# Masked cross-attention followed by a top-2 mixture-of-experts feed-forward layer

A Trainium2 kernel in raw Bass, and a series of changes to it. Each change is traced through the code, then its result is given.

Each engine runs its own hand-written queue inside `nc.Block()`, and named semaphores alone order the queues against each other. `over_batches` walks the B batches in a skewed pipeline: SP loads `x`, context and weight pieces, DVE and pool normalize, PE transposes and multiplies, and ACT copies out of PSUM and takes the exponential. A sort by matrix products with one-hot rows (`hot_row`, `hot_val`, `ps_inv`) then assigns tokens to NBLK blocks of 128 slots. `over_blocks` walks these blocks: pool gathers rows, PE does the gate, up and down products, and pool adds the result into `out` by an indirect DMA. Float32 operands are split into high and low parts (`w_hi`, `w_lo`, `hid_hi`, `hid_lo`), and most block buffers have two slots chosen by `u % 2` or `v % 2`.

## The inputs

The reference program's inputs, by name, type and shape:

~~~text
x: float32 [16, 128, 512]
ctx_2048: float32 [16, 128, 512]
mask_BxS2_bk0: bool [16, 128]
L0_ffn_w_gate_router: float32 [8, 512]
L0_ffn_w_gate_proj: float32 [8, 192, 512]
L0_ffn_w_up_proj: float32 [8, 192, 512]
L0_ffn_w_down_proj: float32 [8, 512, 192]
~~~

## The kernel

This version passes the check below. Parts that the changes do not touch are left out, as marked.

~~~python
from contextlib import ExitStack
import concourse.bass as bass
from concourse import mybir
ALU = mybir.AluOpType
ACT = mybir.ActivationFunctionType
AX = mybir.AxisListType
F32 = mybir.dt.float32
F32R = mybir.dt.float32r
F16 = mybir.dt.float16
BF16 = mybir.dt.bfloat16
I32 = mybir.dt.int32
U32 = mybir.dt.uint32
P = 128
EPS = 1e-5
TOP_K = 2
MASKED = -1e30
LOWEST = -3e38
def xattn_moe_kernel(nc, x, ctx_tokens, mask, router_t, weights, out):
    B, S, D = x.shape
    E = router_t.shape[2]
    KD = D // P
    F = 192
    FB = F - P
    T = B * S
    NBLK = (TOP_K * T + E * (P - 1)) // P
    NA = TOP_K * B
    WGU = KD * 2 * F
    WA0 = E * WGU
    WCH = (WA0 + E * D) // B
    WBCH = E * D // B
    SCALE = float(D) ** -0.5
    CHUNK = 8
    VALUES = 5
    assert S == P and FB == P // 2 and E * B == P and WCH + WBCH == weights.shape[2]
    xn2_rows = nc.dram_tensor("xn2_rows", (T + P, D), F32).ap()
    with ExitStack() as ctx:
        def sem(name):
            return ctx.enter_context(nc.semaphore(name))
        def sb(name, shape, dt, scope=ctx):
            return scope.enter_context(nc.sbuf_tensor(name, shape, dt))
        def ps(name, shape, dt, scope=ctx):
            return scope.enter_context(nc.psum_tensor(name, shape, dt))
        w_hi = sb("w_hi", [P, WA0 + E * D], F32R)
        w_lo = sb("w_lo", [P, WA0 + E * D], F32R)
        w_rest = sb("w_rest", [P, E * D], F32R)
        x1 = sb("x1", [P, B, D], F32)
        ident = sb("ident", [P, P], F32)
# ... lines 48 to 65 left out
        with ExitStack() as a:
# ... lines 67 to 79 left out
            w_stage = sb("w_stage", [P, 2, WCH + WBCH], F32, a)
            bn_a = sb("bn_a", [P, 2, 6], F32, a)
            bn_b = sb("bn_b", [P, 6], F32, a)
            mv1 = sb("mv1", [P, 2, 2], F32, a)
            mv2 = sb("mv2", [P, 2, 2], F32, a)
            var1 = sb("var1", [P, 2], F32, a)
# ... lines 86 to 129 left out
        with ExitStack() as c:
# ... lines 131 to 136 left out
            hid = sb("hid", [P, 2, 2, P], F32, c)
            hid_hi = sb("hid_hi", [P, 2, 2, P], F32R, c)
            hid_lo = sb("hid_lo", [P, 2, 2, P], F32R, c)
            y = sb("y", [P, 2, D], F32, c)
# ... lines 141 to 173 left out
        bias_ready = sem("bias_ready")
        bn1_done = sem("bn1_done")
        mv1_done = sem("mv1_done")
        var1_done = sem("var1_done")
        rstd1_done = sem("rstd1_done")
# ... lines 179 to 192 left out
        x1_done = sem("x1_done")
        x1_stored = sem("x1_stored")
        zeros_made = sem("zeros_made")
        pads_stored = sem("pads_stored")
# ... lines 197 to 217 left out
        rows_done = sem("rows_done")
        hot_row_done = sem("hot_row_done")
        hot_blk_done = sem("hot_blk_done")
        inverted = sem("inverted")
# ... lines 222 to 233 left out
        h_hi = sem("h_hi")
        h_lo = sem("h_lo")
        down = sem("down")
        y_done = sem("y_done")
        idx_out_done = sem("idx_out_done")
        scattered = [sem(f"scattered{u}") for u in range(2)]
        waits_alone = sem("waits_alone")
        block = ctx.enter_context(nc.Block())
        def over_batches(eng, step, ahead, behind):
            rounds = (B - 4 - ahead) // 4
            for i in range(-ahead, 4):
                step(0, i)
            with eng.Fori(0, rounds) as r:
                for u in range(4, 8):
                    step(r, u)
            for i in range(4 + 4 * rounds, B + behind):
                step(0, i)
        def on(r, u, shift, n=B):
            return not isinstance(r, int) or 0 <= 4 * r + u + shift < n
        def over_blocks(eng, step, ahead, behind):
            rounds = (NBLK - 4 - ahead) // 2
            for i in range(-ahead, 4):
                step(0, i)
            with eng.Fori(0, rounds) as r:
                for u in range(4, 6):
                    step(r, u)
            for i in range(4 + 2 * rounds, NBLK + behind):
                step(0, i)
        def has(r, u, shift):
            return not isinstance(r, int) or 0 <= u + shift < NBLK
        def wait_alone(eng, signal, value):
            eng.wait_ge(signal, value)
            eng.sem_inc(waits_alone, 1)
        @block.sync
        def _(sp):
            def batch(r, u):
                i = 4 * r + u
                if on(r, u, 4):
                    if on(r, u, 0):
                        sp.wait_ge(bn1_done, i + 1)
                    sp.dma_start(x1[:, i + 4, :], x[i + 4]).then_inc(x_loaded[u % 4], 16)
                if on(r, u, 3):
                    if on(r, u, -1):
                        sp.wait_ge(read_out, i)
                    sp.dma_start(ctx_in[:, (u + 3) % 4, :], ctx_tokens[i + 3]).then_inc(ctx_loaded[(u + 3) % 4], 16)
                if isinstance(r, int) and u == -3:
                    sp.dma_start(mask_words[:, :, :], mask.partition_broadcast(P)).then_inc(mask_loaded, 16)
                    sp.dma_start(router_w[:, :, :], router_t).then_inc(router_loaded, 16)
                if on(r, u, 2):
                    if on(r, u, 0):
                        sp.wait_ge(w_hi_done, i + 1)
                        sp.wait_ge(w_lo_done, i + 1)
                        sp.wait_ge(rest_lo_done, i + 1)
                    sp.dma_start(w_stage[:, u % 2, :], weights[i + 2]).then_inc(w_loaded[u % 2], 16)
                if isinstance(r, int) and u == -1:
                    sp.wait_ge(zeros_made, 1)
                    sp.dma_start(xn2_rows[T:T + P, :], xn2[:, 1, :]).then_inc(pads_stored, 16)
                    sp.dma_start(out[T:T + P, :], xn2[:, 1, :]).then_inc(pads_stored, 16)
                if on(r, u, -2):
                    sp.wait_ge(xn2_done, i - 1)
                    sp.dma_start(xn2_rows[bass.ds((i - 2) * P, P), :],
                                 xn2[:, u % 2, :]).then_inc(xn2_stored[u % 2], 16)
            over_batches(sp, batch, 4, 2)
            sp.wait_ge(x1_done, B)
            for i in range(0, B, 4):
                sp.dma_start(out[i * P:(i + 4) * P, :].rearrange("(b p) d -> p b d", p=P),
                             x1[:, i:i + 4, :]).then_inc(x1_stored, 16)
            sp.wait_ge(x1_stored, 16 * (B // 4))
            sp.wait_ge(scattered[0], 16 * ((NBLK + 1) // 2))
            sp.wait_ge(scattered[1], 16 * (NBLK // 2))
        @block.gpsimd
        def _(pool):
# ... lines 306 to 308 left out
            g.memset(ident[:, :], 0.0).then_inc(const_made, 1)
            pool.wait_ge(const_made, 2)
            g.affine_select(out=ident[:, :], in_=ident[:, :], compare_op=ALU.not_equal, fill=1.0, base=0,
                            pattern=[[-1, P]], channel_multiplier=1).then_inc(const_made, 1)
            g.memset(xn2[:, 1, :], 0.0).then_inc(zeros_made, 1)
            def batch(r, u):
                i = 4 * r + u
                if on(r, u, 2):
                    pool.wait_ge(mv1_done, i + 3)
                    g.tensor_tensor(var1[:, u % 2:u % 2 + 1], mv1[:, u % 2, 1:2], eps_col[:, :], ALU.add).then_inc(var1_done, 1)
                    pool.wait_ge(var1_done, i + 3)
                    if on(r, u, 1):
                        pool.wait_ge(xn_done, i + 2)
                    g.tensor_tensor(rstd1[:, :], var1[:, u % 2:u % 2 + 1], minus_half[:, :], ALU.pow).then_inc(rstd1_done, 1)
                if on(r, u, 0):
                    pool.wait_ge(w_hi_done, i + 1)
                    lower(i, u, 0)
                if on(r, u, -2):
                    pool.wait_ge(mv2_done, i - 1)
                    g.tensor_tensor(var2[:, u % 2:u % 2 + 1], mv2[:, u % 2, 1:2], eps_col[:, :],
                                    ALU.add).then_inc(var2_done, 1)
                    pool.wait_ge(var2_done, i - 1)
                    if on(r, u, -3):
                        pool.wait_ge(xn2_done, i - 2)
                    g.tensor_tensor(rstd2[:, :], var2[:, u % 2:u % 2 + 1], minus_half[:, :], ALU.pow).then_inc(rstd2_done, 1)
                if on(r, u, 0):
                    lower(i, u, 1).then_inc(w_lo_done, 1)
            def lower(i, u, half):
                n = WCH // 2
                return g.tensor_tensor(w_lo[:, bass.ds(i * WCH + half * n, n)],
                                       w_stage[:, u % 2, half * n:(half + 1) * n],
                                       w_hi[:, bass.ds(i * WCH + half * n, n)].bitcast(F32), ALU.subtract)
            def sort_constants():
# ... lines 342 to 354 left out
                g.memset(before_expert[:, :, :], 1.0).then_inc(const_made, 1)
                pool.wait_ge(const_made, 11)
                g.affine_select(out=before_expert[:, :, :], in_=before_expert[:, :, :], compare_op=ALU.is_gt,
                                fill=0.0, base=0, pattern=[[1, E], [-1, E]],
                                channel_multiplier=0).then_inc(const_made, 1)
                g.affine_select(out=before_token[:, :], in_=ones16[:, :], compare_op=ALU.is_gt,
                                fill=0.0, base=0, pattern=[[1, P]],
                                channel_multiplier=-1).then_inc(const_made, 1)
                pool.wait_ge(batch_made, 1)
                g.affine_select(out=before_batch[:, :, :], in_=before_batch[:, :, :], compare_op=ALU.is_gt,
                                fill=0.0, base=0, pattern=[[E, B], [0, E]],
                                channel_multiplier=-1).then_inc(batch_made, 1)
            sort_constants()
            over_batches(pool, batch, 2, 3)
            def then(ins):
                ins.then_inc(split_step, 1)
                split[0] += 1
                pool.wait_ge(split_step, split[0])
            split = [0]
            pool.wait_ge(gate_done, 1)
            then(g.tensor_copy(values[:, 1, :], gate[:, :]))
            then(g.tensor_tensor(gate_rest[:, 0, :], gate[:, :], values[:, 1, :], ALU.subtract))
            then(g.tensor_copy(values[:, 2, :], gate_rest[:, 0, :]))
            then(g.tensor_tensor(gate_rest[:, 1, :], gate_rest[:, 0, :], values[:, 2, :], ALU.subtract))
            then(g.tensor_copy(values[:, 3, :], gate_rest[:, 1, :]))
            pool.wait_ge(hot_blk_done, 1)
            for first in range(0, NA, NA // 2):
                n = slice(first, first + NA // 2)
                for k in (3, 4):
                    hot = g.tensor_tensor(hot_val[:, n, k, :], hot_blk[:, n, :],
                                          values[:, k - 1, n].unsqueeze(2).to_broadcast([P, NA // 2, NBLK]),
                                          ALU.mult)
                hot.then_inc(hot_val_pool, 1)
            pool.wait_ge(slot_token_done, 1)
            pool.wait_ge(pads_stored, 32)
            pool.wait_ge(xn2_stored[0], 16 * (B // 2))
            pool.wait_ge(xn2_stored[1], 16 * (B // 2))
            def blocks(r, u):
                b = 2 * r + u
                if has(r, u, 3):
                    v = u + 3
                    if has(r, u, 1):
                        pool.wait_ge(gathered[v % 2], 16 * r + 16 * ((v - 2) // 2 + 1))
                        pool.wait_ge(g_turned, b + 2)
                    g.tensor_copy(idx[v % 2][:, :], slot_token[:, bass.ds(b + 3, 1)]).then_inc(idx_done, 1)
                    wait_alone(pool, idx_done, b + 4)
                    g.indirect_dma_start(out=xg[:, v % 2, :], out_offset=None, in_=xn2_rows[:, :],
                                         in_offset=bass.IndirectOffsetOnAxis(ap=idx[v % 2][:, 0:1], axis=0)
                                         ).then_inc(gathered[v % 2], 16)
                if has(r, u, -3):
                    v = u - 3
                    if has(r, u, -4):
                        pool.wait_ge(scattered[(v - 1) % 2], 16 * r + 16 * ((v - 1) // 2 + 1))
                    else:
                        pool.wait_ge(x1_stored, 16 * (B // 4))
                    g.tensor_copy(idx_out[v % 2][:, :], slot_token[:, bass.ds(b - 3, 1)]).then_inc(idx_out_done, 1)
                    pool.wait_ge(idx_out_done, b - 2)
                    wait_alone(pool, y_done, b - 2)
                    g.indirect_dma_start(out=out[:, :],
                                         out_offset=bass.IndirectOffsetOnAxis(ap=idx_out[v % 2][:, 0:1], axis=0),
                                         in_=y[:, v % 2, :], in_offset=None,
                                         compute_op=ALU.add).then_inc(scattered[v % 2], 16)
            over_blocks(pool, blocks, 3, 3)
        @block.tensor
        def _(pe):
            t = nc.tensor
            pe.wait_ge(const_made, 3)
            pe.wait_ge(router_loaded, 16)
            def batch(r, u):
                i = 4 * r + u
                if on(r, u, -1):
                    pe.wait_ge(exp_done, i)
                    if on(r, u, -2):
                        pe.wait_ge(pt_ready, i - 1)
                    t.transpose(ps_p[:, 0:P], probs[:, :], ident[:, :]).then_inc(p_turned, 1)
                if on(r, u, 0):
                    pe.wait_ge(xt_ready, i + 1)
                    pe.wait_ge(ct_ready, i + 1)
                    if on(r, u, -1):
                        pe.wait_ge(top_done, i)
                    for k in range(KD):
                        mm = t.matmul(ps_s[:, 0:P], xn_t[:, k, :], ctx_t[:, k, :],
                                      start=(k == 0), stop=(k == KD - 1))
                    mm.then_inc(scored, 1)
                if on(r, u, 1):
                    v = u + 1
                    pe.wait_ge(ctx_loaded[v % 4], 16 * r + 16 * (v // 4 + 1))
                    for k in range(KD):
                        mm = t.transpose(ps_c[:, k, :], ctx_in[:, v % 4, k * P:(k + 1) * P], ident[:, :])
                    mm.then_inc(c_turned, 1)
                    pe.wait_ge(xn_done, i + 2)
                    for k in range(KD):
                        mm = t.transpose(ps_x[:, k, :], xn[:, k * P:(k + 1) * P], ident[:, :])
                    mm.then_inc(x_turned, 1)
                if on(r, u, -4):
                    pe.wait_ge(x2t_ready, i - 3)
                    for k in range(KD):
                        mm = t.matmul(ps_router[:, bass.ds((i - 4) * E, E)], xn2_t[:, k, :], router_w[:, k, :],
                                      start=(k == 0), stop=(k == KD - 1))
                    mm.then_inc(routed, 1)
                if on(r, u, -3):
                    pe.wait_ge(xn2_done, i - 2)
                    for k in range(KD):
                        mm = t.transpose(ps_x2[:, k, :], xn2[:, (u - 3) % 2, k * P:(k + 1) * P], ident[:, :])
                    mm.then_inc(x2_turned, 1)
                if on(r, u, -1):
                    pe.wait_ge(pt_ready, i)
                    if on(r, u, -3):
                        pe.wait_ge(x1_done, i - 2)
                    t.matmul(ps_r[:, (u - 1) % 2, :], probs_t[:, :], ctx_in[:, (u - 1) % 4, :],
                             start=True, stop=True).then_inc(read_out, 1)
            over_batches(pe, batch, 1, 4)
            pe.wait_ge(hot16_done, 1)
            t.matmul(ps_total[:, 0:1], hot16.rearrange("p b e -> p (b e)"), ones16[:, 0:1],
                     start=True, stop=True).then_inc(totaled, 1)
            pe.wait_ge(totals_done, 1)
            pe.wait_ge(batch_made, 2)
            t.matmul(ps_count[:, 0:E], totals[:, :], same_expert[:, :], start=True, stop=True).then_inc(ranked, 1)
            pe.wait_ge(const_made, 13)
            t.matmul(ps_rank[:, 0:P], before_token[:, :], hot16.rearrange("p b e -> p (b e)"),
                     start=True, stop=False)
            t.matmul(ps_rank[:, 0:P], totals[:, :], before_batch.rearrange("p b e -> p (b e)"),
                     start=False, stop=True).then_inc(ranked, 1)
            for n in range(NA):
                if n % CHUNK == 0:
                    pe.wait_ge(hot_row_done, n // CHUNK + 1)
                if n % (NA // 2) == 0:
                    pe.wait_ge(hot_val_done, n // (NA // 2) + 1)
                    pe.wait_ge(hot_val_pool, n // (NA // 2) + 1)
                mm = t.matmul(ps_inv[:, 0:VALUES * NBLK], hot_row[:, n, :],
                              hot_val[:, n, :, :].rearrange("p v b -> p (v b)"),
                              start=(n == 0), stop=(n == NA - 1))
            mm.then_inc(inverted, 1)
            pe.wait_ge(w_hi_done, B)
            pe.wait_ge(w_lo_done, B)
            pe.wait_ge(rest_lo_done, B)
            pe.wait_ge(blk_done, 1)
            pe.wait_ge(slot_token_done, 1)
            def expert_of(b):
                return pe.value_load(blk_expert[0:1, bass.ds(b, 1)], min_val=0, max_val=E - 1)
            def blocks(r, u):
                b = 2 * r + u
                if has(r, u, 0):
                    e = expert_of(b)
                if has(r, u, -2):
                    e_down = expert_of(b - 2)
                if has(r, u, 0):
                    pe.wait_ge(g_hi, b + 1)
                    pe.wait_ge(g_lo, b + 1)
                    if has(r, u, -2):
                        pe.wait_ge(hid_done, b - 1)
                    n = 0
                    for k in range(KD):
                        for lhs, w in ((xg_hi, w_hi), (xg_hi, w_lo), (xg_lo, w_hi)):
                            mm = t.matmul(ps_gu[:, u % 2, 0:2 * F], lhs[:, u % 2, k, :],
                                          w[:, bass.ds(e * WGU + k * 2 * F, 2 * F)],
                                          start=(n == 0), stop=(n == 3 * KD - 1))
                            n += 1
                    mm.then_inc(gate_up, 1)
                if has(r, u, 2):
                    v = u + 2
                    pe.wait_ge(gathered[v % 2], 16 * r + 16 * (v // 2 + 1))
                    if has(r, u, 0):
                        pe.wait_ge(g_lo, b + 1)
                        pe.wait_ge(g_hi, b + 1)
                    for k in range(KD):
                        mm = t.transpose(ps_xg[:, v % 2, k, :], xg[:, v % 2, k * P:(k + 1) * P], ident[:, :])
                    mm.then_inc(g_turned, 1)
                if has(r, u, -1):
                    v = u - 1
                    pe.wait_ge(hid_done, b)
                    if has(r, u, -3):
                        pe.wait_ge(h_hi, b - 2)
                        pe.wait_ge(h_lo, b - 2)
                    for half in range(2):
                        mm = t.transpose(ps_h[:, v % 2, half * P:(half + 1) * P], hid[:, v % 2, half, :], ident[:, :])
                    mm.then_inc(h_turned, 1)
                if has(r, u, -2):
                    pe.wait_ge(h_hi, b - 1)
                    pe.wait_ge(h_lo, b - 1)
                    if has(r, u, -4):
                        pe.wait_ge(y_done, b - 3)
                    first = bass.ds(e_down * D + WA0, D)
                    rest = bass.ds(e_down * D, D)
                    products = (
                        (hid_hi[:, u % 2, 0, :], w_hi[:, first]),
                        (hid_hi[:, u % 2, 0, :], w_lo[:, first]),
                        (hid_lo[:, u % 2, 0, :], w_hi[:, first]),
                        (hid_hi[:, u % 2, 1, :], w_rest[:, rest]),
                        (hid_lo[0:FB, u % 2, 1, :], w_rest[0:FB, rest]),
                    )
                    for n, (lhs, w) in enumerate(products):
                        mm = t.matmul(ps_y[:, u % 2, :], lhs, w, start=(n == 0), stop=(n == len(products) - 1))
                    mm.then_inc(down, 1)
            over_blocks(pe, blocks, 2, 2)
        @block.scalar
        def _(act):
            s = nc.scalar
            def batch(r, u):
                i = 4 * r + u
                if on(r, u, -1):
                    act.wait_ge(p_turned, i)
                    if on(r, u, -2):
                        act.wait_ge(read_out, i - 1)
                    s.activation(probs_t[:, :], ps_p[:, 0:P], ACT.Copy).then_inc(pt_ready, 1)
                if on(r, u, 0):
                    act.wait_ge(w_loaded[u % 2], 32 * r + 16 * (u // 2 + 1))
                    s.activation(w_rest[:, bass.ds(i * WBCH, WBCH)], w_stage[:, u % 2, WCH:WCH + WBCH],
                                 ACT.Copy).then_inc(rest_hi_done, 1)
                    s.activation(w_hi[:, bass.ds(i * WCH, WCH)], w_stage[:, u % 2, 0:WCH],
                                 ACT.Copy).then_inc(w_hi_done, 1)
                    act.wait_ge(neg_done, i + 1)
                    if on(r, u, -1):
                        act.wait_ge(p_turned, i)
                    s.activation(probs[:, :], scores[:, :], ACT.Exp, bias=neg_top[:, :],
                                 accum_out=psum_p[:, :]).then_inc(exp_done, 1)
                if on(r, u, 1):
                    if isinstance(r, int) and u == -1:
                        act.wait_ge(bias_done, 1)
                    s.activation(bias_now[:, (u + 1) % 2, :], bias[:, bass.ds(i + 1, 1), :].rearrange("p o m -> p (o m)"),
                                 ACT.Copy).then_inc(bias_ready, 1)
                    act.wait_ge(c_turned, i + 2)
                    if on(r, u, 0):
                        act.wait_ge(scored, i + 1)
                    s.activation(ctx_t[:, :, :], ps_c[:, :, :], ACT.Copy).then_inc(ct_ready, 1)
                    act.wait_ge(x_turned, i + 2)
                    s.activation(xn_t[:, :, :], ps_x[:, :, :], ACT.Copy).then_inc(xt_ready, 1)
                if on(r, u, -3):
                    act.wait_ge(x2_turned, i - 2)
                    if on(r, u, -4):
                        act.wait_ge(routed, i - 3)
                    s.activation(xn2_t[:, :, :], ps_x2[:, :, :], ACT.Copy).then_inc(x2t_ready, 1)
# ... lines 587 to 592 left out
            def blocks(r, u):
                b = 2 * r + u
                if has(r, u, 0):
                    act.wait_ge(gate_up, b + 1)
                    if has(r, u, -2):
                        act.wait_ge(hid_done, b - 1)
                    s.activation(act_g[:, u % 2, :], ps_gu[:, u % 2, 0:F], ACT.Silu).then_inc(silu_done, 1)
                if has(r, u, 2):
                    v = u + 2
                    act.wait_ge(g_turned, b + 3)
                    if has(r, u, 0):
                        act.wait_ge(gate_up, b + 1)
                    s.activation(xg_hi[:, v % 2, :, :], ps_xg[:, v % 2, :, :], ACT.Copy).then_inc(g_hi, 1)
                if has(r, u, -1):
                    v = u - 1
                    act.wait_ge(h_turned, b)
                    if has(r, u, -3):
                        act.wait_ge(down, b - 2)
                    s.activation(hid_hi[:, v % 2, :, :], ps_h[:, v % 2, 0:2 * P],
                                 ACT.Copy).then_inc(h_hi, 1)
                if has(r, u, -2):
                    act.wait_ge(down, b - 1)
                    if has(r, u, -4):
                        act.wait_ge(scattered[u % 2], 16 * r + 16 * ((u - 4) // 2 + 1))
                    s.activation(y[:, u % 2, :], ps_y[:, u % 2, :], ACT.Copy,
                                 scale=gate_slot[:, bass.ds(b - 2, 1)]).then_inc(y_done, 1)
            over_blocks(act, blocks, 2, 2)
        @block.vector
        def _(dve):
# ... lines 622 to 629 left out
            def batch(r, u):
                i = 4 * r + u
                if on(r, u, -2):
                    dve.wait_ge(factor_done, i - 1)
                    dve.wait_ge(read_out, i - 1)
                    v_.scalar_tensor_tensor(x1[:, i - 2, :], ps_r[:, u % 2, :], factor[:, u % 2, :],
                                            x1[:, i - 2, :], ALU.mult, ALU.add).then_inc(x1_done, 1)
                if on(r, u, 0):
                    if on(r, u, -1):
                        dve.wait_ge(exp_done, i)
                    dve.wait_ge(bias_ready, i + 1)
                    wait_alone(dve, scored, i + 1)
                    v_.tensor_tensor_reduce(scores[:, :], ps_s[:, 0:P], bias_now[:, u % 2, :], SCALE, LOWEST,
                                            ALU.add, ALU.max, top[:, :]).then_inc(top_done, 1)
                if on(r, u, -2):
                    wait_alone(dve, x1_done, i - 1)
                    v_.bn_stats(bn_b[:, :], x1[:, i - 2, :]).then_inc(bn2_done, 1)
                if on(r, u, 0):
                    dve.wait_ge(top_done, i + 1)
                    v_.tensor_scalar(neg_top[:, :], top[:, :], -1.0, None, ALU.mult).then_inc(neg_done, 1)
                if on(r, u, 3):
                    v = u + 3
                    wait_alone(dve, x_loaded[v % 4], 16 * r + 16 * (v // 4 + 1))
                    v_.bn_stats(bn_a[:, (u + 3) % 2, :], x1[:, i + 3, :]).then_inc(bn1_done, 1)
                if on(r, u, -2):
                    wait_alone(dve, bn2_done, i - 1)
                    v_.bn_aggr(mv2[:, u % 2, :], bn_b[:, :]).then_inc(mv2_done, 1)
                if on(r, u, 3):
                    wait_alone(dve, bn1_done, i + 4)
                    v_.bn_aggr(mv1[:, (u + 3) % 2, :], bn_a[:, (u + 3) % 2, :]).then_inc(mv1_done, 1)
                if on(r, u, 2):
                    dve.wait_ge(rstd1_done, i + 3)
                    if on(r, u, 1):
                        dve.wait_ge(x_turned, i + 2)
                    v_.tensor_scalar(xn[:, :], x1[:, i + 2, :], mv1[:, u % 2, 0:1], rstd1[:, :],
                                     ALU.subtract, ALU.mult).then_inc(xn_done, 1)
                if on(r, u, 0):
                    dve.wait_ge(exp_done, i + 1)
                    v_.reciprocal(inv_p[:, :], psum_p[:, :]).then_inc(inv_done, 1)
                    dve.wait_ge(rest_hi_done, i + 1)
                    v_.tensor_tensor(w_rest[FB:P, bass.ds(i * WBCH, WBCH)], w_stage[FB:P, u % 2, WCH:WCH + WBCH],
                                     w_rest[FB:P, bass.ds(i * WBCH, WBCH)].bitcast(F32),
                                     ALU.subtract).then_inc(rest_lo_done, 1)
                    dve.wait_ge(inv_done, i + 1)
                    v_.tensor_scalar(factor[:, u % 2, :], inv_p[:, :], valid[:, bass.ds(i, 1)], None,
                                     ALU.mult).then_inc(factor_done, 1)
                if isinstance(r, int) and u == -2:
                    dve.wait_ge(mask_loaded, 16)
                    v_.tensor_copy(bias[:, :, :], mask_u8).then_inc(mask_copied, 1)
                    v_.tensor_reduce(valid[:, :], mask_u8, AX.X, ALU.max).then_inc(valid_done, 1)
                    dve.wait_ge(mask_copied, 1)
                    v_.tensor_scalar(bias[:, :, :], bias[:, :, :], -MASKED / SCALE,
                                     MASKED / SCALE, ALU.mult, ALU.add).then_inc(bias_done, 1)
                    dve.wait_ge(valid_done, 1)
                if on(r, u, -2):
                    dve.wait_ge(rstd2_done, i - 1)
                    if isinstance(r, int) and u == 3:
                        dve.wait_ge(pads_stored, 32)
                    if on(r, u, -4):
# ... lines 689 to 694 left out
            def then(ins):
                chain[0] += 1
                ins.then_inc(sort_step, 1)
                dve.wait_ge(sort_step, chain[0])
            def over_e(m):
                return m.unsqueeze(2).to_broadcast([P, B, E])
# ... lines 701 to 746 left out
            def hot_rows(first):
                n = slice(first, first + CHUNK)
                v_.tensor_tensor(hot_row[:, n, :], row_iota[:, :].unsqueeze(1).to_broadcast([P, CHUNK, P]),
                                 slot_hl[:, 1, n].unsqueeze(2).to_broadcast([P, CHUNK, P]),
                                 ALU.is_equal).then_inc(hot_row_done, 1)
            v_.tensor_tensor(hot_blk[:, :, :], blk_iota[:, :].unsqueeze(1).to_broadcast([P, NA, NBLK]),
                             slot_hl[:, 0, :].unsqueeze(2).to_broadcast([P, NA, NBLK]),
# ... lines 754 to 759 left out
            for first in range(0, NA, NA // 2):
                n = slice(first, first + NA // 2)
                for k in range(3):
                    value = batch_off.rearrange("p k b -> p (k b)")[:, n] if k == 0 else values[:, k - 1, n]
                    hot = v_.tensor_tensor(hot_val[:, n, k, :], hot_blk[:, n, :],
                                           value.unsqueeze(2).to_broadcast([P, NA // 2, NBLK]), ALU.mult)
                hot.then_inc(hot_val_done, 1)
                for row in range(first, first + NA // 2, CHUNK):
                    hot_rows(row)
            then(v_.tensor_tensor(begun[:, :, :], blk_iota[:, :].unsqueeze(2).to_broadcast([P, NBLK, E - 1]),
# ... lines 770 to 773 left out
            def part(k):
                return ps_inv[:, k * NBLK:(k + 1) * NBLK]
# ... lines 776 to 780 left out
            def blocks(r, u):
                b = 2 * r + u
                if has(r, u, 0):
                    dve.wait_ge(silu_done, b + 1)
                    if has(r, u, -2):
                        dve.wait_ge(h_turned, b - 1)
                    v_.tensor_tensor(hid[:, u % 2, 0, :], act_g[:, u % 2, 0:P], ps_gu[:, u % 2, F:F + P],
                                     ALU.mult)
                    v_.tensor_tensor(hid[:, u % 2, 1, :].rearrange("p (h f) -> p h f", h=2),
                                     act_g[:, u % 2, P:F].unsqueeze(1).to_broadcast([P, 2, FB]),
                                     ps_gu[:, u % 2, F + P:2 * F].unsqueeze(1).to_broadcast([P, 2, FB]),
                                     ALU.mult).then_inc(hid_done, 1)
                if has(r, u, 2):
                    v = u + 2
                    dve.wait_ge(g_hi, b + 3)
                    v_.tensor_tensor(xg_lo[:, v % 2, :, :], ps_xg[:, v % 2, :, :],
                                     xg_hi[:, v % 2, :, :].bitcast(F32), ALU.subtract).then_inc(g_lo, 1)
                if has(r, u, -1):
                    v = u - 1
                    dve.wait_ge(h_hi, b)
                    v_.tensor_tensor(hid_lo[:, v % 2, :, :],
                                     ps_h[:, v % 2, 0:2 * P].rearrange("p (h t) -> p h t", h=2),
                                     hid_hi[:, v % 2, :, :].bitcast(F32), ALU.subtract).then_inc(h_lo, 1)
            over_blocks(dve, blocks, 2, 1)
def kernel(x, ctx_2048, mask_BxS2_bk0, L0_ffn_w_gate_router, L0_ffn_w_gate_proj, L0_ffn_w_up_proj,
# ... lines 806 to 810 left out
    P = 128
# ... lines 812 to 814 left out
    B, S, D = x.shape
    E, F, _ = gate.shape
    KD = D // P
# ... lines 818 to 820 left out
    first = dn[:, :P].transpose(1, 0, 2).reshape(P, -1)
    rest = dn[:, P:].transpose(1, 0, 2).reshape(F - P, -1)
    rest = np.concatenate([rest, rest], axis=0)
    main = np.concatenate([gu, first], axis=1)
    w = np.concatenate([a.reshape(P, B, -1) for a in (main, rest)], axis=2).transpose(1, 0, 2)
    arrays = {
        "x": x,
# ... lines 828 to 834 left out
    args = [nc.dram_tensor(k, v.shape, mb.dt.from_np(v.dtype), kind="ExternalInput").ap()
            for k, v in arrays.items()]
    out = nc.dram_tensor("out", (B * S + P, D), mb.dt.float32, kind="ExternalOutput").ap()
# ... lines 838 to 841 left out
~~~

## The check

Each version is built for the chip and then run in the instruction-level simulator with its race detector on. The run must end, and the outputs must be finite and agree with the reference within bounds. A version can fail by a data race (a PSUM bank conflict among them), a semaphore race, a deadlock, NaN or inf, wrong values, a read of memory that it has not written, or a refusal by the build. The simulator fills memory that was never written with NaN and refuses most reads of bytes that still belong to an earlier tile.

## Change 1, to the kernel above

~~~diff
--- before.py
+++ after.py
@@ -531,7 +531,6 @@
                     mm.then_inc(h_turned, 1)
                 if has(r, u, -2):
                     pe.wait_ge(h_hi, b - 1)
-                    pe.wait_ge(h_lo, b - 1)
                     if has(r, u, -4):
                         pe.wait_ge(y_done, b - 3)
                     first = bass.ds(e_down * D + WA0, D)
@@ -539,11 +538,13 @@
                     products = (
                         (hid_hi[:, u % 2, 0, :], w_hi[:, first]),
                         (hid_hi[:, u % 2, 0, :], w_lo[:, first]),
+                        (hid_hi[:, u % 2, 1, :], w_rest[:, rest]),
                         (hid_lo[:, u % 2, 0, :], w_hi[:, first]),
-                        (hid_hi[:, u % 2, 1, :], w_rest[:, rest]),
                         (hid_lo[0:FB, u % 2, 1, :], w_rest[0:FB, rest]),
                     )
                     for n, (lhs, w) in enumerate(products):
+                        if n == 3:
+                            pe.wait_ge(h_lo, b - 1)
                         mm = t.matmul(ps_y[:, u % 2, :], lhs, w, start=(n == 0), stop=(n == len(products) - 1))
                     mm.then_inc(down, 1)
             over_blocks(pe, blocks, 2, 2)
~~~

The PE's `h_lo` wait in the down projection moves from before the five products to just before the fourth, and the `w_rest` product with `hid_hi` now comes third. Two things are to be checked: whether the three products issued before the `h_lo` wait read only data that `h_hi` and earlier waits cover, and whether the five matmuls still form one accumulation group in `ps_y` with the wait inside it.

The first three entries of `products` read `hid_hi[:, u % 2, 0, :]` twice and `hid_hi[:, u % 2, 1, :]` once, against `w_hi`, `w_lo` and `w_rest`. ACT writes both halves of `hid_hi` in one activation that raises `h_hi`, and `pe.wait_ge(h_hi, b - 1)` covers blocks 0 to b - 2. All weights are complete before the loop, by the waits for B on `w_hi_done`, `w_lo_done` and `rest_lo_done`. Both readers of `hid_lo` now stand at n = 3 and n = 4, behind the `h_lo` wait.

`start=(n == 0)` and `stop=(n == len(products) - 1)` follow the enumeration, so the group still opens at 0 and closes at 4. Between n = 2 and n = 3 stands only a wait. The Trainium skill's PSUM page says that only TensorE instructions change the written-bits and that matmuls run in program order, so the partial sum stays intact.

The wait for `y_done` still precedes the first write of the slot, and ACT reads it only after `down`, raised by the fifth product. The DVE's `h_lo` step needs nothing from this group.

Verdict: it passes the check.

Result: the version passed the check.

## Change 2, to the kernel above

~~~diff
--- before.py
+++ after.py
@@ -656,7 +656,7 @@
                     v_.bn_aggr(mv2[:, u % 2, :], bn_b[:, :]).then_inc(mv2_done, 1)
                 if on(r, u, 3):
                     wait_alone(dve, bn1_done, i + 4)
-                    v_.bn_aggr(mv1[:, (u + 3) % 2, :], bn_a[:, (u + 3) % 2, :]).then_inc(mv1_done, 1)
+                    v_.bn_aggr(mv1[:, (u + 3) % 2, :], bn_a[:, :]).then_inc(mv1_done, 1)
                 if on(r, u, 2):
                     dve.wait_ge(rstd1_done, i + 3)
                     if on(r, u, 1):
~~~

The DVE's `bn_aggr` for the first normalization now takes all of `bn_a` as input, where it took the one slot selected by `(u + 3) % 2`. Two things are to be checked: whether everything `bn_aggr` reads from `bn_a` has been written by the time of its first call, and whether each slot of `mv1` receives the statistics of its own batch alone.

`bn_a` has shape `[P, 2, 6]`, so `bn_a[:, :]` takes both slots, twelve values per partition. The DVE's first pass under `on(r, u, 3)` is i = -3, where `(u + 3) % 2` is 0. There `v_.bn_stats(bn_a[:, (u + 3) % 2, :], ...)` writes slot 0 and raises `bn1_done` to 1, and `wait_alone(dve, bn1_done, i + 4)` asks for exactly that 1. The aggregation then runs. Slot 1 belongs to batch 1, whose `bn_stats` comes at i = -2, later on the same queue. The VectorE queue is strict FIFO, so this first `bn_aggr` reads the six values of `bn_a[:, 1, :]` before their writer has been issued. The read covers memory that was never written.

The second place is also broken, from i = -2 on: both slots then hold statistics, but of two different batches, and the mean and variance put into one slot of `mv1` mix them. That would give wrong normalization on a chip too. The unwritten read comes one step earlier and is met first.

Verdict: it reads memory that it has not written, or goes out of bounds.

Result: the version read memory that it had not written, or went out of bounds.

~~~text
RuntimeError: Attempt to read data for sbuf tensor bn_a (id: 43) accessed memory that's partially uninitialized
~~~

## Change 3, to the kernel above

~~~diff
--- before.py
+++ after.py
@@ -269,8 +269,6 @@
             def batch(r, u):
                 i = 4 * r + u
                 if on(r, u, 4):
-                    if on(r, u, 0):
-                        sp.wait_ge(bn1_done, i + 1)
                     sp.dma_start(x1[:, i + 4, :], x[i + 4]).then_inc(x_loaded[u % 4], 16)
                 if on(r, u, 3):
                     if on(r, u, -1):
~~~

The sync engine no longer waits on `bn1_done` before it issues the load of `x[i + 4]` into `x1`. Two things are to be checked: whether the slice `x1[:, i + 4, :]` is free of any earlier access when the load lands, and whether each value of `x_loaded[u % 4]` that the DVE waits for can be reached only by the load it stands for.

`x1` has shape `[P, B, D]`, and each load fills its own slice `x1[:, i + 4, :]`. No slice is loaded twice, and the DVE's reads of a slice stand behind a wait on its load's semaphore, so the data itself has no earlier user to wait for.

The semaphores do repeat: `x_loaded[u % 4]` serves batches i and i + 4. SP loads `x[0]` at i = -4 and raises `x_loaded[0]` to 16; at i = 0 it loads `x[4]` and raises the same semaphore to 32. The DVE's wait for batch 0 asks for at least 16. The removed `sp.wait_ge(bn1_done, i + 1)` held the second load until the `bn_stats` behind that wait had finished. Before the `x[4]` load SP now meets only the wait on `zeros_made`, which a pool memset raises, and which tells nothing about the DVE's wait.

Both loads can therefore be in flight while the DVE still waits for 16. The Trainium skill's DMA page states that engine completions of a later DMA can fill the count of an earlier one. The wait may then pass with `x[0]` only partly landed.

Verdict: it fails with a semaphore race.

Result: the version failed with a semaphore race.

~~~text
SemaphoreRace: SP (I-66) increments semaphore 105:x_loaded0 from 16 to 32 and is not ordered after DVE (I-2644)'s wait for it >= 16, which can be met by SP (I-52) (incremented it to 16) and also by this update: on hardware the wait may pass after either.
~~~

## Change 4, to the kernel above

~~~diff
--- before.py
+++ after.py
@@ -403,13 +403,15 @@
                                          ).then_inc(gathered[v % 2], 16)
                 if has(r, u, -3):
                     v = u - 3
-                    if has(r, u, -4):
-                        pool.wait_ge(scattered[(v - 1) % 2], 16 * r + 16 * ((v - 1) // 2 + 1))
-                    else:
-                        pool.wait_ge(x1_stored, 16 * (B // 4))
+                    if has(r, u, -5):
+                        pool.wait_ge(scattered[v % 2], 16 * r + 16 * ((v - 2) // 2 + 1))
                     g.tensor_copy(idx_out[v % 2][:, :], slot_token[:, bass.ds(b - 3, 1)]).then_inc(idx_out_done, 1)
                     pool.wait_ge(idx_out_done, b - 2)
-                    wait_alone(pool, y_done, b - 2)
+                    pool.wait_ge(y_done, b - 2)
+                    if has(r, u, -4):
+                        wait_alone(pool, scattered[(v - 1) % 2], 16 * r + 16 * ((v - 1) // 2 + 1))
+                    else:
+                        wait_alone(pool, x1_stored, 16 * (B // 4))
                     g.indirect_dma_start(out=out[:, :],
                                          out_offset=bass.IndirectOffsetOnAxis(ap=idx_out[v % 2][:, 0:1], axis=0),
                                          in_=y[:, v % 2, :], in_offset=None,
@@ -476,8 +478,7 @@
             t.matmul(ps_rank[:, 0:P], totals[:, :], before_batch.rearrange("p b e -> p (b e)"),
                      start=False, stop=True).then_inc(ranked, 1)
             for n in range(NA):
-                if n % CHUNK == 0:
-                    pe.wait_ge(hot_row_done, n // CHUNK + 1)
+                pe.wait_ge(hot_row_done, n + 1)
                 if n % (NA // 2) == 0:
                     pe.wait_ge(hot_val_done, n // (NA // 2) + 1)
                     pe.wait_ge(hot_val_pool, n // (NA // 2) + 1)
~~~

The pool engine now fills `idx_out` before waiting for the previous block's scatter, with a new wait for the scatter two blocks back, and the PE waits on `hot_row_done` at every `n`. Two things are to be checked: whether `idx_out[v % 2]` is rewritten only after the scatter reading it has finished, and whether `hot_row_done` reaches `n + 1` for every `n` below `NA`.

Block j = b - 3 writes `idx_out[v % 2]`, last used by block j - 2. Each scatter adds 16 to the semaphore of its parity, and the new wait asks for `16 * r + 16 * ((v - 2) // 2 + 1)`, which is 16 for every block of that parity up to j - 2. At u = 4, r = 0 it asks for 0, for block 1, which has no predecessor. The wait stands before the `tensor_copy`, so this slot is safe.

`hot_row_done` is raised once per `hot_rows` call, and a call fills CHUNK = 8 rows. The DVE's two halves of `range(first, first + NA // 2, CHUNK)` make NA // CHUNK calls. The PE now asks for n + 1, so n = NA // CHUNK asks for one increment more than the DVE ever gives.

The DVE has no further `hot_rows` call, and the PE queue stops there. The matmul that raises `inverted` is never issued, and neither is the PE's block loop. `gate_up` stays at 0, ACT makes no `y`, `y_done` stays at 0, pool issues no scatter, and SP's closing waits on `scattered` cannot be met.

Verdict: it deadlocks.

Result: the version deadlocked.

~~~text
DeadlockException: Deadlock detected!
simulate(): machine quiescent with 41 timeline(s) still parked — deadlock:
  core 0 I-1239: parked on DeviceAcquire { device: Engine { engine: PE, component: WAIT_STAGE }, role: OTHER, parts: DeviceParts { mask: 65535, mode: 0 } }
  core 0 I-1239: parked on SemWait { wait: SyncWait { sync_type: semaphore, id: 168, ant_name: Some("hot_row_done"), wait_mode: sem_ge_imm, wait_value: Some(5), wait_reg: None }, receive_overhead_ns: 29 }
  core 0 I-1241: parked on DeviceAcquire { device: Engine { engine: PE, component: WAIT_STAGE }, role: OTHER, parts: DeviceParts { mask: 65535, mode: 0 } }
  core 0 I-1243: parked on DeviceAcquire { device: Engine { engine: PE, component: WAIT_STAGE }, role: OTHER, parts: DeviceParts { mask: 65535, mode: 0 } }
[cut]
~~~
